# Depthwise 7x7 convolution, MLP block and windowed nearest-neighbour graph convolution

A Trainium2 kernel in raw Bass, and a series of changes to it. Each change is traced through the code, then its result is given.

The kernel runs in three phases, each engine having its own program and every cross-engine order coming from explicit semaphores. The first phase convolves 24 channels through four buffer pairs `toep[b]` and `xrow[b]`: Sync loads a channel, Vector's `duplicate` makes a shifted copy, TensorE multiplies into two PSUM banks per buffer, Scalar and Vector empty one bank each, and Sync stores the result to `conv_d`. The second phase runs 56 steps of layer normalisation and a GELU MLP with a residual, with four rotating buffers for loads and stores and banks 0 to 7 given to fixed roles. The third phase runs 28 iterations of seven windows each: it projects and normalises features, picks eight neighbours by distance, reduces over them, and adds a final projection to the residual. At the start Vector zeroes `toep[b]` and announces it through `toep_zeroed`; Pool zeroes `xrow[b]` and other buffers and announces them through `conv_zeroed` and `zeroed`.

## The inputs

The reference program's inputs, by name, type and shape:

~~~text
x: float32 [32, 24, 56, 56]
L0_conv_conv_w: float32 [24, 1, 7, 7]
L0_conv_conv_b: float32 [24]
L0_conv_ln_g: float32 [24]
L0_conv_ln_b: float32 [24]
L0_conv_w1: float32 [24, 96]
L0_conv_b1: float32 [96]
L0_conv_w2: float32 [96, 24]
L0_conv_b2: float32 [24]
L0_conv_layer_scale: float32 [24, 1, 1]
L1_conv_fc1_w: float32 [24, 24]
L1_conv_fc1_b: float32 [24]
L1_conv_fc1_s: float32 [24]
L1_conv_fc1_t: float32 [24]
L1_conv_ew: float32 [48, 48]
L1_conv_eb: float32 [48]
L1_conv_es: float32 [48]
L1_conv_et: float32 [48]
L1_conv_fc2_w: float32 [24, 48]
L1_conv_fc2_b: float32 [24]
L1_conv_fc2_s: float32 [24]
L1_conv_fc2_t: float32 [24]
~~~

## The kernel

This version passes the check below. Parts that the changes do not touch are left out, as marked.

~~~python
import concourse.bass as bass
import concourse.mybir as mybir
from contextlib import ExitStack
B, C, HW = 32, 24, 56
F = 4 * C
O = 2 * C
KS = 7
PAD = KS // 2
WS = 8
NN = WS * WS
NB = 8
NBP = 3
IMG = HW * HW
CHAN = C * IMG
G = 4
Q = B // (2 * G)
SR = WS
L = SR * HW
NS = HW // SR
NI = Q * NS
NSTEP = 2 * NI
WX = HW // WS
NBLK = 4
LB = L // NBLK
NU = NI * WX
W2 = HW // 2
NSH = (KS + 1) // 2
NCB = 4
ICH = B // 2
KC = 64 + HW
ZL = 2 * HW - 1
NEG = -16384.0
TAKEN = 2.0 ** 100
COLS = {}
# ... lines 35 to 44 left out
NCOL = _at
def build(nc, x, zfilt, params, out):
    F32, BF = mybir.dt.float32, mybir.dt.bfloat16
    ALU, ACT = mybir.AluOpType, mybir.ActivationFunctionType
    ctx = ExitStack()
    with ctx:
        def sb(name, shape, dt=F32):
            return ctx.enter_context(nc.sbuf_tensor(name, shape, dt))
        def sem(name):
            return ctx.enter_context(nc.semaphore(name))
        def at_least(eng, s, count):
            if isinstance(count, int) and count <= 0:
                return
            eng.wait_ge(s, count)
        conv_d = nc.dram_tensor("conv_d", (C, 2, HW, B, W2), F32, kind="Internal").ap()
        x1_d = nc.dram_tensor("x1_d", (NI, G, 2 * C, L), F32, kind="Internal").ap()
        par = sb("par", [128, NCOL])
        def P(name):
            a, n = COLS[name]
            return par[:, a:a + n]
        toep = [sb(f"toep{i}", [KC, NSH, KC]) for i in range(NCB)]
        xrow = [sb(f"xrow{i}", [KC, B, HW + 2 * PAD]) for i in range(NCB)]
        NBUF = 4
# ... lines 68 to 116 left out
        hq = sb("hq", [2 * O, 2, G, NN])
        gg = sb("gg", [2 * O, 2, G, NN])
        og = sb("og", [2 * O, 2, G, SR, WX, WS])
        bank = ctx.enter_context(nc.psum_tensor("bank", [128, 8, 512], F32))
        par_in, zeroed, mhalf_set, ready, lnb_dot, wq_set = sem("par_in"), sem("zeroed"), sem("mhalf_set"), sem("ready"), sem("lnb_dot"), sem("wq_set")
        conv_in = [sem(f"conv_in{i}") for i in range(NCB)]
        conv_dup, conv_zeroed, toep_zeroed = sem("conv_dup"), sem("conv_zeroed"), sem("toep_zeroed")
        conv_mm = sem("conv_mm")
        conv_evac_a, conv_evac_v = sem("conv_evac_a"), sem("conv_evac_v")
        conv_out = [sem(f"conv_out{i}") for i in range(NCB)]
        h_in = [sem(f"h_in{i}") for i in range(NBUF)]
        x_in = [sem(f"x_in{i}") for i in range(NBUF)]
        x1_out = [sem(f"x1_out{i}") for i in range(NBUF)]
        ctr_d, var_d, mm1_d, mm2_d = sem("ctr_d"), sem("var_d"), sem("mm1_d"), sem("mm2_d")
        sq_d, gelu_d, ve_d, pow_d, hn_d, x1_dn = (sem("sq_d"), sem("gelu_d"), sem("ve_d"), sem("pow_d"), sem("hn_d"),
                                                  sem("x1_dn"))
        hcs_d, rse_d, rb_d = sem("hcs_d"), sem("rse_d"), sem("rb_d")
        s = {}
        for name in ("fc1_mm", "y_done", "ysq_done", "norm_mm", "nv_done", "rn_done", "rne_done", "rn_mm", "rnt_done", "xa_done", "xasq_done",
# ... lines 136 to 138 left out
                     "geg_done", "og_done", "fc2_mm", "fc2_out", "fin_done"):
            s[name] = sem("g_" + name)
        x1t_in = [sem(f"x1t_in{i}") for i in range(2)]
        x1r_in = [sem(f"x1r_in{i}") for i in range(2)]
        final_out = [sem(f"final_out{i}") for i in range(2)]
        CL = ICH * W2
        block = ctx.enter_context(nc.Block())
        @block.sync
        def _(sp):
            sp.dma_start(par[:, :], params).then_inc(par_in, 16)
            def load_channel(c, b):
                sp.dma_start(xrow[b][0:HW, :, PAD:PAD + HW], x[:, c, :, :].rearrange("b h w -> h b w")
                             ).then_inc(conv_in[b], 16)
                for pi, po, s0, kx0 in ((0, 0, 0, 0), (1, 1, 0, 0), (1, 0, 0, 1), (0, 1, 1, 1)):
                    src = zfilt[c, kx0:KS, 0:HW]
                    n = (KS - kx0 + 1) // 2
                    band = bass.AP(tensor=src.tensor, offset=src.offset, ap=[[1, HW], [2 * ZL, n], [1, HW]])
                    sp.dma_start(toep[b][64 * pi:64 * pi + HW, s0:s0 + n, 64 * po:64 * po + HW], band
                                 ).then_inc(conv_in[b], 16)
            def store_channel(c, b):
                sp.wait_ge(conv_evac_a, c + 1)
                sp.wait_ge(conv_evac_v, c + 1)
                for p in range(2):
                    sp.dma_start(conv_d[c, p, :, :, :].rearrange("h b v -> h (b v)"), cvo[b][64 * p:64 * p + HW, :]
                                 ).then_inc(conv_out[b], 16)
            for b in range(NCB):
                sp.wait_ge(conv_zeroed, b + 1)
                sp.wait_ge(toep_zeroed, b + 1)
                load_channel(b, b)
            with sp.Fori(0, C // NCB - 1) as j:
                for b in range(NCB):
                    sp.wait_ge(conv_mm, NCB * j + (b + 1))
                    load_channel(NCB * j + (NCB + b), b)
                    store_channel(NCB * j + b, b)
            for b in range(NCB):
                store_channel(C - NCB + b, b)
            for b in range(NCB):
                sp.wait_ge(conv_out[b], 32 * (C // NCB))
            sp.wait_ge(zeroed, 1)
            def load_h(m, r):
                i, u = m // 2, r % 2
                q, st = i // NS, i % NS
                at_least(sp, ctr_d, m - NBUF + 1)
                for g in range(G):
                    sp.dma_start(ht[32 * g:32 * g + C, r, :].rearrange("c (p h v) -> c p h v", p=2, v=W2),
                                 conv_d[:, :, bass.ds((NS - 1) * SR - SR * st, SR), 8 * q + 2 * g + u, :]
                                 ).then_inc(h_in[r], 16)
            def load_x(m, r):
                i, u = m // 2, r % 2
                q, st = i // NS, i % NS
                at_least(sp, x1_dn, m - NBUF + 1)
                for g in range(G):
                    sp.dma_start(xt[32 * g:32 * g + C, r, :],
                                 x[8 * q + 2 * g + u, :, bass.ts(st, SR), :].rearrange("c h w -> c (h w)")
                                 ).then_inc(x_in[r], 16)
            def store_step(m, r):
                i, u = m // 2, r % 2
                sp.wait_ge(x1_dn, m + 1)
                for g in range(G):
                    sp.dma_start(x1_d[i, g, u * C:(u + 1) * C, :], x1o[32 * g:32 * g + C, r, :]).then_inc(x1_out[r], 16)
# ... lines 199 to 209 left out
            for r in range(NBUF):
                store_step(NSTEP - 2 * NBUF + r, r)
                load_x(NSTEP - NBUF + r, r)
            def load_iter(i, b):
                at_least(sp, s["fc1_mm"], 2 * (i - 1))
                for g in range(G):
                    sp.dma_start(x1t[32 * g:32 * g + C, b, :, :],
                                 x1_d[i, g, :, :].rearrange("(u c) l -> c u l", u=2)).then_inc(x1t_in[b], 16)
            def load_res(i, b):
                at_least(sp, s["fin_done"], 2 * (i - 1))
                for h in range(2):
                    sp.dma_start(x1r[64 * h:64 * h + 2 * C, b, :, :],
                                 x1_d[i, h:G:2, :, :].rearrange("g p l -> p g l")).then_inc(x1r_in[b], 16)
            def store_iter(i, b):
                q, st = i // NS, i % NS
                sp.wait_ge(s["fin_done"], 2 * (i + 1))
                for h in range(2):
                    for gp in range(2):
                        dst = out[bass.ds(8 * q + 4 * gp + 2 * h, 2), :, bass.ts(st, SR), :]
                        sp.dma_start(dst.rearrange("b c h w -> (b c) (h w)"), outs[64 * h:64 * h + 2 * C, b, gp, :]
                                     ).then_inc(final_out[b], 16)
            for r in range(NBUF):
                sp.wait_ge(x1_out[r], 16 * G * (NSTEP // NBUF - 1))
            sp.wait_ge(ctr_d, NSTEP)
            for b in range(2):
                load_iter(b, b)
            for r in range(NBUF):
                store_step(NSTEP - NBUF + r, r)
            for b in range(2):
                load_res(b, b)
            load_iter(2, 0)
            for r in range(NBUF):
                sp.wait_ge(x1_out[r], 16 * G * (NSTEP // NBUF))
            with sp.Fori(0, NI // 2 - 2) as j:
                for b in range(2):
                    load_iter(2 * j + (b + 3), 1 - b)
                    store_iter(2 * j + b, b)
                    load_res(2 * j + (b + 2), b)
# ... lines 248 to 252 left out
                store_iter(NI - 2 + b, b)
            for b in range(2):
                sp.wait_ge(final_out[b], 64 * (NI // 2))
        @block.gpsimd
        def _(pool):
            for b in range(NCB):
                nc.gpsimd.memset(xrow[b][:, :, :], 0.0).then_inc(conv_zeroed, 1)
            nc.gpsimd.memset(mhalf[:, :], -0.5).then_inc(mhalf_set, 1)
            nc.gpsimd.memset(rse[:, :, :, :, :], 0.0)
            nc.gpsimd.memset(rne[:, :, :, :], 1.0)
            for t in (ht, xt):
                last = nc.gpsimd.memset(t[:, :, :], 0.0)
            last.then_inc(zeroed, 1)
            nc.gpsimd.memset(xam[:, :, :, :, :, :], 0.0)
            nc.gpsimd.memset(pb[:, :, :, :, :], 0.0).then_inc(zeroed, 1)
            pool.wait_ge(mhalf_set, 1)
            def inv_std(m):
                pool.wait_ge(ve_d, m + 1)
                at_least(pool, rse_d, m)
                nc.gpsimd.tensor_tensor(rs[:, :], ve[:, :], mhalf[0:LB, 0:NBLK * G], ALU.pow).then_inc(pow_d, 1)
            inv_std(0)
            with pool.Fori(1, NSTEP) as m:
                inv_std(m)
            def inv_norm(i):
                pool.wait_ge(s["nv_done"], i + 1)
                at_least(pool, s["rne_done"], i)
                nc.gpsimd.tensor_tensor(rn[:, :], nv[:, :], mhalf[:, :], ALU.pow).then_inc(s["rn_done"], 1)
            def add_q(n, k):
                pool.wait_ge(s["q_done"], n + 1)
                pool.wait_ge(s["node_done"], n + 1)
                at_least(pool, s["geg_done"], n)
                nc.gpsimd.tensor_tensor(hq[:, :, :, :].rearrange("p h g i -> p h (g i)"),
                                        red9[:, :, :, :].rearrange("p h g i -> p h (g i)"),
                                        qs[:, k, :, :].rearrange("p g i -> p (g i)").unsqueeze(1).broadcast_to(
                                            [2 * O, 2, G * NN]), ALU.add).then_inc(s["addq_done"], 1)
            def some_onehot(n, k):
                for t in range(NB - NBP, NB):
                    last = nc.gpsimd.tensor_scalar(onehot[:, k, :, t, :], slot[:, k, :, :], float(t + 1 - 99), None,
                                                   ALU.is_equal)
                last.then_inc(s["onehot_pool"], 1)
            def scale_y(i, b, k):
                lo, hi = ((0, 4), (4, WX))[k]
                pool.wait_ge(s["rnt_done"], 2 * i + (k + 1))
                nc.gpsimd.tensor_tensor(xa[:, b, lo:hi, :, :].rearrange("p w u i -> p (w u i)"),
                                        rnt[:, lo:hi, :, :].rearrange("p w u i -> p (w u i)"),
                                        yb[:, b, lo:hi, :, :].rearrange("p w u i -> p (w u i)"), ALU.mult
                                        ).then_inc(s["xa_done"], 1)
            def add_x(i, b, old, gp):
                if gp == 0:
                    pool.wait_ge(x1r_in[b], 32 * (old + 1))
                pool.wait_ge(s["fc2_out"], 2 * i + (gp + 1))
                nc.gpsimd.tensor_tensor(outs[:, b, gp, :], outs[:, b, gp, :], x1r[:, b, gp, :], ALU.add
                                        ).then_inc(s["fin_done"], 1)
            def pool_slot(n, i, j, r, add=True, ahead1=True, pre=True, post=True):
                wx, b = r % WX, r // WX
                if pre and wx == 2:
# ... lines 309 to 336 left out
        def _(act):
            act.wait_ge(par_in, 16)
            def conv_leave(j, b):
                act.wait_ge(conv_mm, NCB * j + (b + 1))
                at_least(act, conv_out[b], 32 * j)
                nc.scalar.activation(cvo[b][:, 0:CL], bank[0:KC, 2 * b, 0:CL], ACT.Identity,
                                     bias=P("conv_b")[0:KC, bass.ds(NCB * j + b, 1)], scale=1.0
                                     ).then_inc(conv_evac_a, 1)
            for b in range(NCB):
                conv_leave(0, b)
            with act.Fori(1, C // NCB) as j:
                for b in range(NCB):
                    conv_leave(j, b)
            def square(m, r):
                act.wait_ge(ctr_d, m + 1)
                nc.scalar.activation(sq[:, :], bank[:, 0, 0:L], ACT.Square).then_inc(sq_d, 1)
                at_least(act, hn_d, m - NBUF + 1)
                nc.scalar.copy(hcs[:, r % NBUF, :], bank[:, 0, 0:L]).then_inc(hcs_d, 1)
            def gelu(m, r):
                for t in range(3):
                    act.wait_ge(mm1_d, 3 * m + (t + 1))
                    nc.scalar.activation(gl[:, t, :], bank[:, 3 + t, 0:L], ACT.Gelu, bias=b1s[:, t:t + 1], scale=1.0
                                         ).then_inc(gelu_d, 1)
            act.wait_ge(ready, 1)
            act.wait_ge(zeroed, 2)
            for m in range(3):
                square(m, m)
            for m in range(NBUF):
                square(m + 3, m + 3)
                gelu(m, m)
            with act.Fori(1, NSTEP // NBUF - 1) as j:
                for r in range(NBUF):
                    square(NBUF * j + (r + 3), r + 3)
                    gelu(NBUF * j + r, r)
            for m in range(NSTEP - NBUF, NSTEP):
                if m + 3 < NSTEP:
                    square(m + 3, m + 3)
                gelu(m, m)
            def make_y(i, b):
                for u in range(2):
                    act.wait_ge(s["fc1_mm"], 2 * i + (u + 1))
                    nc.scalar.activation(yb[:, b, :, u, :], bank[:, 6 + u, 0:L].rearrange("p (w i) -> p w i", w=WX), ACT.Identity, bias=c1[:, 0:1],
                                         scale=P("s1")).then_inc(s["y_done"], 1)
            def square_y(i, b):
                act.wait_ge(s["y_done"], 2 * (i + 1))
                nc.scalar.activation(sq2[:, :], yb[:, b, :, :, :].rearrange("p w u i -> p (w u i)"), ACT.Square).then_inc(s["ysq_done"], 1)
            def square_xa(i, b):
                act.wait_ge(s["xa_done"], 2 * (i + 1))
                nc.scalar.activation(sq2[:, :], xa[:, b, :, :, :].rearrange("p w u i -> p (w u i)"), ACT.Square).then_inc(s["xasq_done"], 1)
            def take_norm(i, k):
                lo, hi = ((0, 4), (4, WX))[k]
                act.wait_ge(s["rn_mm"], 2 * i + (k + 1))
                nc.scalar.copy(rnt[:, lo:hi, :, :].rearrange("p w u i -> p (w u i)"),
                               bank[:, 6 + k, 0:(hi - lo) * 2 * NN]).then_inc(s["rnt_done"], 1)
            def take_xb(i, b, u):
                act.wait_ge(s["half_mm"], 2 * i + (u + 1))
                nc.scalar.copy(xb[:, b, :, :, :].rearrange("p w u i -> p (w u i)")[:, u * L:(u + 1) * L],
                               bank[:, 6 + u, 0:L]).then_inc(s["xb_done"], 1)
            def spread_xa(i, b, g):
                at_least(act, s["dist_mm"], WX * (i - 1))
                nc.scalar.copy(xam[32 * g:32 * g + 32, b, :, :, g, :].rearrange("p w u i -> p (w u) i"),
                               xa[32 * g:32 * g + 32, b, :, :, :].rearrange("p w u i -> p (w u) i")
                               ).then_inc(s["xam_done"], 1)
            def fc2_leave(i, b, old, gp):
                act.wait_ge(s["fc2_mm"], 2 * (2 * i + (gp + 1)))
                if gp == 0:
                    at_least(act, final_out[b], 64 * old)
                nc.scalar.activation(outs[:, b, gp, :], bank[:, 6 + gp, 0:L], ACT.Identity, bias=c2[:, 0:1], scale=1.0
                                     ).then_inc(s["fc2_out"], 1)
            def split(n, k, part, waits, done):
                act.wait_ge(waits, n + 1)
                src = bank[:, 3, 0:G * O].rearrange("p (g o) -> p g o", g=G)
                for u in range(2):
                    last = nc.scalar.copy(pb[64 * u:64 * u + 64, k, part, :, u * O:(u + 1) * O],
                                          src[64 * u:64 * u + 64, :, :])
                last.then_inc(done, 1)
            def act_slot(n, i, j, r, gather=True, add=True, ahead1=True, ahead2=True, pre=True, post=True, early=True):
                wx, b = r % WX, r // WX
                if ahead1:
# ... lines 416 to 422 left out
                if ahead2:
                    act.wait_ge(s["mt_mm"], n + 3)
                    nc.scalar.copy(mts[:, :], bank[:, 4, 0:G * NN]).then_inc(s["mts_done"], 1)
                if ahead1:
# ... lines 427 to 431 left out
                if add:
                    act.wait_ge(s["addq_done"], n)
                    at_least(act, s["og_done"], n - 1)
                    nc.scalar.activation(gg[:, :, :, :], hq[:, :, :, :], ACT.Gelu, bias=gb[0:2 * O, 0:1], scale=1.0
                                         ).then_inc(s["geg_done"], 1)
                if gather:
                    act.wait_ge(s["self_mm"], n + 1)
                    at_least(act, s["addq_done"], n - 1)
                    nc.scalar.copy(qs[:, r % 2, :, :].rearrange("p g i -> p (g i)"), bank[0:2 * O, 5, G * NN:2 * G * NN]
                                   ).then_inc(s["q_done"], 1)
                if ahead2:
                    act.wait_ge(s["slot_mm"], n + 3)
                    at_least(act, s["onehot_done"], n + 1)
                    if NBP:
# ... lines 446 to 451 left out
                if pre and wx == 1:
                    take_norm(i + 1, 0)
                if pre and wx == 3:
                    take_xb(i + 1, (b + 1) % 2, 1)
                if post and wx in (4, 5):
                    fc2_leave(i - 1, (b + 1) % 2, j, wx - 4)
                if early and wx == 6:
                    make_y(i + 2, b)
            make_y(0, 0)
            square_y(0, 0)
            for k in range(2):
                take_norm(0, k)
            square_xa(0, 0)
            for u in range(2):
                take_xb(0, 0, u)
            for g in range(G):
                spread_xa(0, 0, g)
            act_slot(-2, -1, -1, 12, gather=False, add=False, ahead1=False, pre=False, post=False)
# ... lines 470 to 478 left out
                         early=i + 2 < NI)
            act_slot(NU, NI, 0, 0, gather=False, ahead1=False, ahead2=False, pre=False, post=False)
            for gp in range(2):
                fc2_leave(NI - 1, 1, NI // 2 - 1, gp)
        @block.vector
        def _(dve):
            for b in range(NCB):
                nc.vector.memset(toep[b][:, :, :], 0.0).then_inc(toep_zeroed, 1)
            def duplicate(j, b):
                dve.wait_ge(conv_in[b], 80 * (j + 1))
                nc.vector.tensor_copy(xrow[b][64:64 + HW, :, 0:HW + 2 * PAD - 1], xrow[b][0:HW, :, 1:HW + 2 * PAD]
                                      ).then_inc(conv_dup, 1)
            def conv_leave(j, b):
                dve.wait_ge(conv_mm, NCB * j + (b + 1))
                at_least(dve, conv_out[b], 32 * j)
                nc.vector.tensor_scalar(cvo[b][:, CL:2 * CL], bank[0:KC, 2 * b + 1, 0:CL],
                                        P("conv_b")[0:KC, bass.ds(NCB * j + b, 1)], None, ALU.add
                                        ).then_inc(conv_evac_v, 1)
            dve.wait_ge(par_in, 16)
            for b in range(NCB):
                duplicate(0, b)
            conv_leave(0, 0)
            def conv_round(j):
                for b in range(NCB):
                    duplicate(j, b)
                    if b < NCB - 1:
                        conv_leave(j - 1, b + 1)
                    else:
                        conv_leave(j, 0)
            conv_round(1)
            with dve.Fori(2, C // NCB) as j:
                conv_round(j)
            for b in range(1, NCB):
                conv_leave(C // NCB - 1, b)
            dve.wait_ge(lnb_dot, 1)
            nc.vector.tensor_tensor(b1s[:, :], bank[:, 6, 0:3], P("b1"), ALU.add)
            nc.vector.tensor_scalar(w1g[:, :, :].rearrange("p t m -> p (t m)"), P("w1"), P("ln_g"), None, ALU.mult)
            for t in range(3):
                nc.vector.tensor_tensor(w2s[:, t, :], P("w2")[:, 128 * t:128 * t + 128], P("ls_row"), ALU.mult)
            nc.vector.tensor_tensor(b2s[:, :], P("b2"), P("ls"), ALU.mult)
            nc.vector.scalar_tensor_tensor(c1[:, :], P("b1f"), P("s1"), P("t1"), ALU.mult, ALU.add)
            nc.vector.tensor_tensor(wp[:, :].rearrange("p (g o) -> p g o", g=G), P("wb").rearrange("p (g o) -> p g o", g=G),
                                    P("es_row").unsqueeze(1).broadcast_to([128, G, O]), ALU.mult)
# ... lines 522 to 529 left out
            nc.vector.tensor_copy(identb[:, :], P("ident"))
            nc.vector.tensor_scalar(nidentb[:, :], P("ident"), -1.0, None, ALU.mult)
            nc.vector.tensor_scalar(unmark[:, :], P("ident"), 1.0 / TAKEN, None, ALU.mult)
            nc.vector.tensor_copy(prefb[:, :], P("prefix"))
            nc.vector.tensor_copy(negb[:, :, :], P("negi").unsqueeze(1).broadcast_to([128, G, NN]))
            nc.vector.tensor_copy(i2b[:, :], P("i2")).then_inc(ready, 1)
            dve.wait_ge(ready, 1)
            dve.wait_ge(zeroed, 1)
            def add_eps(m):
                dve.wait_ge(var_d, m + 1)
                at_least(dve, pow_d, m)
                nc.vector.tensor_scalar(ve[:, :], bank[0:LB, 2, 0:NBLK * G], 1e-5, None, ALU.add).then_inc(ve_d, 1)
            def spread_std(m, r):
                dve.wait_ge(pow_d, m + 1)
                at_least(dve, rb_d, m - 1)
                nc.vector.tensor_copy(rse[:, r % 2, :, :, 0:C].rearrange("p k g c -> p (k g) c"),
                                      rs[:, :].unsqueeze(2).broadcast_to([LB, NBLK * G, C])).then_inc(rse_d, 1)
            def normalise(m, r):
                dve.wait_ge(rb_d, m + 1)
                dve.wait_ge(hcs_d, m + 1)
                at_least(dve, mm1_d, 3 * (m - 1))
                nc.vector.tensor_tensor(hn[:, r % 2, :], bank[:, 1, 0:L], hcs[:, r % NBUF, :], ALU.mult
                                        ).then_inc(hn_d, 1)
            def residual(m, r, old):
                dve.wait_ge(mm2_d, m + 1)
                dve.wait_ge(x_in[r % NBUF], 16 * G * (old + 1))
                at_least(dve, x1_out[r % NBUF], 16 * G * old)
                nc.vector.scalar_tensor_tensor(x1o[:, r % NBUF, :], bank[:, 6 + r % 2, 0:L], b2s[:, 0:1],
                                               xt[:, r % NBUF, :], ALU.add, ALU.add).then_inc(x1_dn, 1)
            def mlp_slot(m, r, old, first=False):
                end = NSTEP if isinstance(m, int) else 1 << 30
                now = m if isinstance(m, int) else 0
                if not first:
                    residual(m - 1, (r - 1) % NBUF, old)
                if now + 2 < end:
                    spread_std(m + 2, r)
                if now + 1 < end:
                    normalise(m + 1, r + 1)
                if now + 3 < end:
                    add_eps(m + 3)
# ... lines 570 to 575 left out
            for m in range(NBUF):
                mlp_slot(m, m, 0, first=m == 0)
            mlp_slot(NBUF, 0, 0)
            with dve.Fori(1, NSTEP // NBUF - 1) as j:
                for r in range(1, NBUF + 1):
                    mlp_slot(NBUF * j + r, r, j)
            for m in range(NSTEP - NBUF + 1, NSTEP):
                mlp_slot(m, m % NBUF, (m - 1) // NBUF)
            residual(NSTEP - 1, NBUF - 1, NSTEP // NBUF - 1)
            def norms(i):
                dve.wait_ge(s["norm_mm"], i + 1)
                at_least(dve, s["rn_done"], i)
                nc.vector.tensor_scalar(nv[:, :], bank[:, 6, 0:WX * G], 1e-24, None, ALU.max).then_inc(s["nv_done"], 1)
            def spread_norm(i):
                dve.wait_ge(s["rn_done"], i + 1)
                at_least(dve, s["rn_mm"], i)
                nc.vector.tensor_copy(rne[:, :, :, 0:C].rearrange("p w g c -> p (w g) c"),
                                      rn[:, :].unsqueeze(2).broadcast_to([128, WX * G, C])).then_inc(s["rne_done"], 1)
            def dist_of(t):
                return bank[:, 2, t * NN:(t + 1) * NN]
            def top8(k):
                for t in range(G):
                    nc.vector.max(t8[:, G * k + t, :], dist_of(t)).then_inc(s["t8_done"], 1)
            def mark8(n, k):
                for t in range(G):
                    nc.vector.match_replace(marked[:, k, t, :], t8[:, G * k + t, :], dist_of(t), TAKEN
                                            ).then_inc(s["mark_done"], 1)
            def make_onehot(n, k):
                dve.wait_ge(s["slot_done"], n + 1)
                for t in range(NB - NBP):
                    last = nc.vector.tensor_scalar(onehot[:, k, :, t, :], slot[:, k, :, :], float(t + 1 - 99), None,
                                                   ALU.is_equal)
                last.then_inc(s["onehot_done"], 1)
            def reduce(n, k, g, top8s=0):
                dve.wait_ge(s["gat_mm"], G * n + (g + 1))
                src = bank[0:2 * O, g % 2, :].rearrange("p (k i) -> p i k", k=NB)
                for h, op in enumerate((ALU.max, ALU.min)):
                    if h == 1:
                        at_least(dve, s["t8_done"], top8s)
                    nc.vector.tensor_reduce(red[:, k, h, g, :], src, axis=mybir.AxisListType.X, op=op
                                            ).then_inc(s["red_done"], 1)
            def with_self(n, k):
                dve.wait_ge(s["q_done"], n + 1)
                dve.wait_ge(s["red_done"], 2 * G * (n + 1))
                at_least(dve, s["addq_done"], n)
                for h, op in enumerate((ALU.max, ALU.min)):
                    last = nc.vector.tensor_tensor(red9[:, h, :, :].rearrange("p g i -> p (g i)"),
                                                   red[:, k, h, :, :].rearrange("p g i -> p (g i)"),
                                                   bank[0:2 * O, 5, 0:G * NN], op)
                last.then_inc(s["node_done"], 1)
            def best(n, i, wx, b, first):
                dve.wait_ge(s["geg_done"], n + 1)
                if wx == 0 and not first:
                    dve.wait_ge(s["fc2_mm"], G * (i - 1))
                nc.vector.tensor_tensor(og[:, b, :, :, wx, :],
                                        gg[:, 0, :, :].rearrange("p g (r c) -> p g r c", c=WS),
                                        gg[:, 1, :, :].rearrange("p g (r c) -> p g r c", c=WS), ALU.max
                                        ).then_inc(s["og_done"], 1)
            def dve_slot(n, i, r, gather=True, ahead1=True, ahead3=True, pre=True, first=False):
                wx, b = r % WX, r // WX
                if gather and not (first and r < 2):
# ... lines 637 to 655 left out
                    if not gather:
                        dve.wait_ge(s["t8_done"], G * (n + 4))
                if gather:
                    reduce(n, r % 2, 3, top8s=G * (n + 4) if ahead3 else 0)
                if ahead3:
                    mark8(n + 3, (r + 1) % 2)
            norms(0)
            spread_norm(0)
            for n in (-3, -2, -1):
                dve_slot(n, -1, n + 2 * WX, gather=False, ahead1=False, pre=False)
            make_onehot(0, 0)
            for n in range(3 * WX):
                dve_slot(n, n // WX, n % (2 * WX), first=n < 2 * WX)
            with dve.Fori(1, NI // 2 - 1) as j:
                for r in range(WX, 3 * WX):
                    dve_slot(2 * WX * j + r, 2 * j + r // WX, r % (2 * WX))
# ... lines 672 to 677 left out
        def _(pe):
            mm = nc.tensor.matmul
            def conv_channel(j, b):
                pe.wait_ge(conv_dup, NCB * j + (b + 1))
                at_least(pe, conv_evac_a, NCB * j + (b - NCB + 1))
                at_least(pe, conv_evac_v, NCB * j + (b - NCB + 1))
                for sh in range(NSH):
                    for ch in range(2):
                        last = mm(bank[0:KC, 2 * b + ch, 0:CL].rearrange("p (b v) -> p b v", v=W2), toep[b][:, sh, :],
                                  xrow[b][:, ICH * ch:ICH * (ch + 1), 2 * sh:2 * sh + HW - 1:2],
                                  start=sh == 0, stop=sh == NSH - 1)
                last.then_inc(conv_mm, 1)
            for b in range(NCB):
                conv_channel(0, b)
            with pe.Fori(1, C // NCB) as j:
                for b in range(NCB):
                    conv_channel(j, b)
            pe.wait_ge(par_in, 16)
            pe.wait_ge(conv_evac_v, C)
            pe.wait_ge(conv_evac_a, C)
            for t in range(3):
                last = mm(bank[:, 6, t:t + 1], P("w1")[:, 128 * t:128 * t + 128], P("ln_b"), start=True, stop=True)
            last.then_inc(lnb_dot, 1)
            pe.wait_ge(ready, 1)
            pe.wait_ge(zeroed, 1)
            def centre(m, r, old):
                pe.wait_ge(h_in[r % NBUF], 16 * G * (old + 1))
                at_least(pe, hcs_d, m)
                mm(bank[:, 0, 0:L].rearrange("c (h v p) -> c h v p", p=2, v=W2), P("center"),
                   ht[:, r % NBUF, :].rearrange("c (p h v) -> c h v p", p=2, v=W2)[:, ::-1, :, :], start=True, stop=True
                   ).then_inc(ctr_d, 1)
            def variance(m):
                pe.wait_ge(sq_d, m + 1)
                at_least(pe, ve_d, m)
                for k in range(NBLK):
                    last = mm(bank[0:LB, 2, G * k:G * k + G], sq[:, LB * k:LB * k + LB], P("mean4"), start=True, stop=True)
                last.then_inc(var_d, 1)
            def turn_std(m, r):
                pe.wait_ge(rse_d, m + 1)
                at_least(pe, hn_d, m)
                for k in range(NBLK):
                    last = mm(bank[:, 1, LB * k:LB * k + LB], rse[:, r % 2, k, :, :].rearrange("p g c -> p (g c)"),
                              P("ident")[0:LB, 0:LB], start=True, stop=True)
                last.then_inc(rb_d, 1)
            def expand(m, r):
                pe.wait_ge(hn_d, m + 1)
                for t in range(3):
                    at_least(pe, gelu_d, 3 * (m - 1) + (t + 1))
                    mm(bank[:, 3 + t, 0:L], w1g[:, t, :], hn[:, r % 2, :], start=True, stop=True).then_inc(mm1_d, 1)
            def contract(m, r):
                at_least(pe, x1_dn, m - 1)
                for t in range(3):
                    pe.wait_ge(gelu_d, 3 * m + (t + 1))
                    last = mm(bank[:, 6 + r % 2, 0:L], w2s[:, t, :], gl[:, t, :], start=t == 0, stop=t == 2)
                last.then_inc(mm2_d, 1)
            def mlp_slot(m, r, j, first=False):
                end = NSTEP if isinstance(m, int) else 1 << 30
                now = m if isinstance(m, int) else 0
                if not first:
                    contract(m - 1, r - 1)
                if now + 3 < end:
                    centre(m + 3, r + 3, j + (r + 3) // NBUF)
                expand(m, r)
                if now + 1 < end:
                    turn_std(m + 1, r + 1)
                if now + 3 < end:
                    variance(m + 3)
# ... lines 745 to 747 left out
            turn_std(0, 0)
            for m in range(NBUF):
                mlp_slot(m, m, 0, first=m == 0)
            with pe.Fori(1, NSTEP // NBUF - 1) as j:
                for r in range(NBUF):
                    mlp_slot(NBUF * j + r, r, j)
            for r in range(NBUF):
                mlp_slot(NSTEP - NBUF + r, r, NSTEP // NBUF - 1)
            contract(NSTEP - 1, NSTEP - 1)
            pe.wait_ge(x1_dn, NSTEP)
            pe.wait_ge(zeroed, 2)
            def fc1(i, b, old, u):
                if u == 0:
                    pe.wait_ge(x1t_in[b], 64 * (old + 1))
                at_least(pe, s["fc2_out"], 2 * (i - 2) + (u - 1))
                mm(bank[:, 6 + u, 0:L].rearrange("p (w r c) -> p w r c", w=WX, c=WS), P("fc1"),
                   x1t[:, b, u, :].rearrange("p (r w c) -> p w r c", w=WX, c=WS), start=True, stop=True
                   ).then_inc(s["fc1_mm"], 1)
            def norm(i):
                pe.wait_ge(s["ysq_done"], i + 1)
                for w in range(WX):
                    last = mm(bank[:, 6, G * w:G * w + G], sq2[:, 128 * w:128 * w + 128], P("norm4"), start=True, stop=True)
                last.then_inc(s["norm_mm"], 1)
            def turn_norm(i, windows):
                pe.wait_ge(s["rne_done"], i + 1)
                for w in windows:
                    last = mm(bank[:, 6 + w // 4, 128 * (w % 4):128 * (w % 4) + 128],
                              rne[:, w, :, :].rearrange("p g c -> p (g c)"), P("ident"), start=True, stop=True)
                    if w in (3, WX - 1):
                        last.then_inc(s["rn_mm"], 1)
            def halfsq(i, b, u, part):
                if part == 0:
                    at_least(pe, s["rnt_done"], 2 * (i + 1))
                    pe.wait_ge(s["xa_done"], 2 * (i + 1))
                    mm(bank[:, 6 + u, 0:L], P("chan"), xa[:, b, :, :, :].rearrange("p w u i -> p (w u i)")[:, L * u:L * u + L],
                       start=True, stop=False)
                else:
                    pe.wait_ge(s["xasq_done"], i + 1)
                    mm(bank[:, 6 + u, 0:L], P("halfsq"), sq2[:, L * u:L * u + L], start=False, stop=True
                       ).then_inc(s["half_mm"], 1)
            def fc2(i, b, g):
                if g == 0:
                    pe.wait_ge(s["og_done"], WX * (i + 1))
                    at_least(pe, s["xb_done"], 2 * (min(i + 3, NI) if isinstance(i, int) else i + 3))
                mm(bank[64 * (g % 2):64 * (g % 2) + 64, 6 + g // 2, 0:L], f2[0:2 * O, :],
                   og[:, b, g, :, :, :].rearrange("p r w c -> p (r w c)"), start=True, stop=True
                   ).then_inc(s["fc2_mm"], 1)
# ... lines 795 to 807 left out
            def project(n, i, b, wx):
                pe.wait_ge(s["y_done"], 2 * (i + 1))
                at_least(pe, s["lo_done"], n)
                both = yb[:, b, wx, :, :].rearrange("p u i -> p (u i)")
                mm(bank[:, 3, 0:G * O], both, wp[:, :], start=True, stop=False, skip_group_check=True
                   ).then_inc(s["p_mm"], 1)
            def subtract(n, k, part, waits, done):
                pe.wait_ge(waits, n + 1)
                for u in range(2):
                    last = mm(bank[:, 3, 0:G * O].rearrange("p (g o) -> p g o", g=G), nidentb[:, :],
                              pb[:, k, part, :, u * O:(u + 1) * O], start=False, stop=part == 1 and u == 1,
                              skip_group_check=True)
                last.then_inc(done, 1)
            def transpose(n, k):
                pe.wait_ge(s["mark_done"], G * (n + 1))
                at_least(pe, s["slot_done"], n)
                for gp in range(2):
                    last = mm(bank[:, 4, 128 * gp:128 * gp + 128],
                              marked[:, k, 2 * gp:2 * gp + 2, :].rearrange("p u j -> p (u j)"), unmark[:, :],
                              start=True, stop=True)
                last.then_inc(s["mt_mm"], 1)
            def ranks(n):
                pe.wait_ge(s["mts_done"], n + 1)
                mm(bank[:, 4, 256:512], prefb[:, :], mts[:, :], start=True, stop=True).then_inc(s["slot_mm"], 1)
            def gather(n, k, g):
                if g == 0:
# ... lines 834 to 842 left out
            def self_and_q(n, k, b, wx, groups):
                at_least(pe, s["node_done"], n)
                at_least(pe, s["q_done"], n)
                for g in groups:
# ... lines 847 to 852 left out
                    if g == G - 1:
                        last.then_inc(s["self_mm"], 1)
            def pe_slot(n, i, j, r, gath=True, ahead1=True, ahead2=True, ahead3=True, pre=True, post=True, early=True):
                wx, b, k = r % WX, r // WX, r % 2
                r2, r3 = (r + 2) % (2 * WX), (r + 3) % (2 * WX)
# ... lines 858 to 897 left out
                if early and wx == 6:
                    fc1(i + 2, b, j + 1, 1)
                if ahead2:
                    project(n + 2, i + (wx + 2) // WX, r2 // WX, r2 % WX)
                if ahead1:
                    gather(n + 1, 1 - k, 0)
                if pre and wx == 1:
                    turn_norm(i + 1, (2, 3))
                if pre and wx == 3:
                    halfsq(i + 1, bn, 1, 1)
            for u in range(2):
                fc1(0, 0, 0, u)
            norm(0)
            turn_norm(0, range(WX))
            for u in range(2):
                halfsq(0, 0, u, 0)
                halfsq(0, 0, u, 1)
            pe_slot(-3, -1, -1, 11, gath=False, ahead1=False, ahead2=False, pre=False, post=False)
            pe_slot(-2, -1, -1, 12, gath=False, ahead1=False, pre=False, post=False)
            pe_slot(-1, -1, -1, 13, gath=False, pre=False, post=False)
            for r in range(2 * WX):
                pe_slot(r, r // WX, 0, r, post=r >= WX)
            with pe.Fori(1, NI // 2 - 1) as j:
                for r in range(2 * WX):
                    pe_slot(2 * WX * j + r, 2 * j + r // WX, j, r)
# ... lines 923 to 928 left out
def kernel(**inputs):
# ... lines 930 to 935 left out
    def P(name):
        at, n = COLS[name]
        return par[:, at:at + n]
# ... lines 939 to 988 left out
    args = [nc.dram_tensor("in_" + n, v.shape, mb.dt.float32, kind="ExternalInput").ap() for n, v in arrays.items()]
    args.append(nc.dram_tensor("out0", (B, C, HW, HW), mb.dt.float32, kind="ExternalOutput").ap())
# ... lines 991 to 994 left out
~~~

## The check

Each version is built for the chip and then run in the instruction-level simulator with its race detector on. The run must end, and the outputs must be finite and agree with the reference within bounds. A version can fail by a data race (a PSUM bank conflict among them), a semaphore race, a deadlock, NaN or inf, wrong values, a read of memory that it has not written, or a refusal by the build. The simulator fills memory that was never written with NaN and refuses most reads of bytes that still belong to an earlier tile.

## Change 1, to the kernel above

~~~diff
--- before.py
+++ after.py
@@ -9,7 +9,7 @@
 WS = 8
 NN = WS * WS
 NB = 8
-NBP = 3
+NBP = 4
 IMG = HW * HW
 CHAN = C * IMG
 G = 4
@@ -256,7 +256,10 @@
         @block.gpsimd
         def _(pool):
             for b in range(NCB):
-                nc.gpsimd.memset(xrow[b][:, :, :], 0.0).then_inc(conv_zeroed, 1)
+                nc.gpsimd.memset(toep[b][:, :, :], 0.0)
+                nc.gpsimd.memset(xrow[b][:, :, 0:PAD], 0.0)
+                nc.gpsimd.memset(xrow[b][:, :, HW + PAD:HW + 2 * PAD], 0.0)
+                nc.gpsimd.memset(xrow[b][32:64, :, PAD:HW + PAD], 0.0).then_inc(conv_zeroed, 1)
             nc.gpsimd.memset(mhalf[:, :], -0.5).then_inc(mhalf_set, 1)
             nc.gpsimd.memset(rse[:, :, :, :, :], 0.0)
             nc.gpsimd.memset(rne[:, :, :, :], 1.0)
~~~

The change raises `NBP` from 3 to 4, adds Pool memsets of each `toep[b]` beside the Vector ones, and replaces the whole-buffer memset of `xrow[b]` with three partial ones. Two things are to be checked: whether the Pool and Vector memsets of `toep[b]` are ordered against each other, and whether the partial memsets, `load_channel` and `duplicate` together write every element of `xrow[b]` that `conv_channel` reads.

Pool's program begins with `nc.gpsimd.memset(toep[b][:, :, :], 0.0)` for b = 0, which carries no increment. Vector's program still begins with `nc.vector.memset(toep[b][:, :, :], 0.0).then_inc(toep_zeroed, 1)` for b = 0. Each writes all 120 partitions and all 4 * 120 = 480 elements of `toep[0]`, and neither engine executes a wait first. The two writes are unordered, a data race met at Vector's first instruction. Both store 0.0 and Sync waits for both engines before the band DMAs, so on a chip this pair alone would still leave zeros.

`xrow[b]` gets columns 0:3 and 59:62 zeroed on every partition and columns 3:59 on partitions 32 to 63. `load_channel` fills columns 3:59 of partitions 0 to 55, and `duplicate` fills columns 0:61 of 64 to 119. `conv_channel` reads columns 0 to 60, so coverage holds.

A second fault is that Pool's third and fourth memsets, which start at partitions 0 and 32, give partitions 32 to 47 to different Q7 cores without a wait, since a core's share of a memset is counted from the memset's start partition. It needs Pool's fourth instruction, so the `toep[0]` pair comes first.

Verdict: it fails with a data race.

Result: the version failed with a data race.

~~~text
RaceCondition: Single-core race (core 0)
WRITE(toep0) without proper synchronization with prior op WRITE(toep0) which is Pool instruction #5, but this WRITE is only synchronized with Pool instructions through #4.
Prior Instruction I-1114 :  PL Memset out=[dt.float32@toep0_set:[[480, 120], [1, 480]]] mode=Const constant=0 
Current Instruction I-3412 : DVE Memset out=[dt.float32@toep0_set:[[480, 120], [1, 480]]] mode=Const constant=0  update:S[toep_zeroed]++1
~~~

## Change 2, to the kernel above

~~~diff
--- before.py
+++ after.py
@@ -142,6 +142,7 @@
         x1r_in = [sem(f"x1r_in{i}") for i in range(2)]
         final_out = [sem(f"final_out{i}") for i in range(2)]
         CL = ICH * W2
+        EARLY = (0, 2)
         block = ctx.enter_context(nc.Block())
         @block.sync
         def _(sp):
@@ -230,10 +231,12 @@
                                      ).then_inc(final_out[b], 16)
             for r in range(NBUF):
                 sp.wait_ge(x1_out[r], 16 * G * (NSTEP // NBUF - 1))
-            sp.wait_ge(ctr_d, NSTEP)
-            for b in range(2):
-                load_iter(b, b)
+            sp.wait_ge(ctr_d, NSTEP - 2)
+            load_iter(0, 0)
             for r in range(NBUF):
+                if r == 2:
+                    sp.wait_ge(ctr_d, NSTEP)
+                    load_iter(1, 1)
                 store_step(NSTEP - NBUF + r, r)
             for b in range(2):
                 load_res(b, b)
@@ -368,14 +371,10 @@
                 for r in range(NBUF):
                     square(NBUF * j + (r + 3), r + 3)
                     gelu(NBUF * j + r, r)
-            for m in range(NSTEP - NBUF, NSTEP):
-                if m + 3 < NSTEP:
-                    square(m + 3, m + 3)
-                gelu(m, m)
-            def make_y(i, b):
+            def make_y(i, b, banks=(6, 7)):
                 for u in range(2):
                     act.wait_ge(s["fc1_mm"], 2 * i + (u + 1))
-                    nc.scalar.activation(yb[:, b, :, u, :], bank[:, 6 + u, 0:L].rearrange("p (w i) -> p w i", w=WX), ACT.Identity, bias=c1[:, 0:1],
+                    nc.scalar.activation(yb[:, b, :, u, :], bank[:, banks[u], 0:L].rearrange("p (w i) -> p w i", w=WX), ACT.Identity, bias=c1[:, 0:1],
                                          scale=P("s1")).then_inc(s["y_done"], 1)
             def square_y(i, b):
                 act.wait_ge(s["y_done"], 2 * (i + 1))
@@ -383,11 +382,11 @@
             def square_xa(i, b):
                 act.wait_ge(s["xa_done"], 2 * (i + 1))
                 nc.scalar.activation(sq2[:, :], xa[:, b, :, :, :].rearrange("p w u i -> p (w u i)"), ACT.Square).then_inc(s["xasq_done"], 1)
-            def take_norm(i, k):
+            def take_norm(i, k, banks=(6, 7)):
                 lo, hi = ((0, 4), (4, WX))[k]
                 act.wait_ge(s["rn_mm"], 2 * i + (k + 1))
                 nc.scalar.copy(rnt[:, lo:hi, :, :].rearrange("p w u i -> p (w u i)"),
-                               bank[:, 6 + k, 0:(hi - lo) * 2 * NN]).then_inc(s["rnt_done"], 1)
+                               bank[:, banks[k], 0:(hi - lo) * 2 * NN]).then_inc(s["rnt_done"], 1)
             def take_xb(i, b, u):
                 act.wait_ge(s["half_mm"], 2 * i + (u + 1))
                 nc.scalar.copy(xb[:, b, :, :, :].rearrange("p w u i -> p (w u i)")[:, u * L:(u + 1) * L],
@@ -457,10 +456,15 @@
                     fc2_leave(i - 1, (b + 1) % 2, j, wx - 4)
                 if early and wx == 6:
                     make_y(i + 2, b)
-            make_y(0, 0)
-            square_y(0, 0)
+            for m in range(NSTEP - NBUF, NSTEP):
+                if m + 3 < NSTEP:
+                    square(m + 3, m + 3)
+                gelu(m, m)
+                if m == NSTEP - 3:
+                    make_y(0, 0, banks=EARLY)
+                    square_y(0, 0)
             for k in range(2):
-                take_norm(0, k)
+                take_norm(0, k, banks=EARLY)
             square_xa(0, 0)
             for u in range(2):
                 take_xb(0, 0, u)
@@ -699,7 +703,7 @@
                 last = mm(bank[:, 6, t:t + 1], P("w1")[:, 128 * t:128 * t + 128], P("ln_b"), start=True, stop=True)
             last.then_inc(lnb_dot, 1)
             pe.wait_ge(ready, 1)
-            pe.wait_ge(zeroed, 1)
+            pe.wait_ge(zeroed, 2)
             def centre(m, r, old):
                 pe.wait_ge(h_in[r % NBUF], 16 * G * (old + 1))
                 at_least(pe, hcs_d, m)
@@ -751,27 +755,22 @@
             with pe.Fori(1, NSTEP // NBUF - 1) as j:
                 for r in range(NBUF):
                     mlp_slot(NBUF * j + r, r, j)
-            for r in range(NBUF):
-                mlp_slot(NSTEP - NBUF + r, r, NSTEP // NBUF - 1)
-            contract(NSTEP - 1, NSTEP - 1)
-            pe.wait_ge(x1_dn, NSTEP)
-            pe.wait_ge(zeroed, 2)
-            def fc1(i, b, old, u):
+            def fc1(i, b, old, u, banks=(6, 7)):
                 if u == 0:
                     pe.wait_ge(x1t_in[b], 64 * (old + 1))
                 at_least(pe, s["fc2_out"], 2 * (i - 2) + (u - 1))
-                mm(bank[:, 6 + u, 0:L].rearrange("p (w r c) -> p w r c", w=WX, c=WS), P("fc1"),
+                mm(bank[:, banks[u], 0:L].rearrange("p (w r c) -> p w r c", w=WX, c=WS), P("fc1"),
                    x1t[:, b, u, :].rearrange("p (r w c) -> p w r c", w=WX, c=WS), start=True, stop=True
                    ).then_inc(s["fc1_mm"], 1)
-            def norm(i):
+            def norm(i, banks=(6, 7)):
                 pe.wait_ge(s["ysq_done"], i + 1)
                 for w in range(WX):
-                    last = mm(bank[:, 6, G * w:G * w + G], sq2[:, 128 * w:128 * w + 128], P("norm4"), start=True, stop=True)
+                    last = mm(bank[:, banks[0], G * w:G * w + G], sq2[:, 128 * w:128 * w + 128], P("norm4"), start=True, stop=True)
                 last.then_inc(s["norm_mm"], 1)
-            def turn_norm(i, windows):
+            def turn_norm(i, windows, banks=(6, 7)):
                 pe.wait_ge(s["rne_done"], i + 1)
                 for w in windows:
-                    last = mm(bank[:, 6 + w // 4, 128 * (w % 4):128 * (w % 4) + 128],
+                    last = mm(bank[:, banks[w // 4], 128 * (w % 4):128 * (w % 4) + 128],
                               rne[:, w, :, :].rearrange("p g c -> p (g c)"), P("ident"), start=True, stop=True)
                     if w in (3, WX - 1):
                         last.then_inc(s["rn_mm"], 1)
@@ -905,10 +904,19 @@
                     turn_norm(i + 1, (2, 3))
                 if pre and wx == 3:
                     halfsq(i + 1, bn, 1, 1)
-            for u in range(2):
-                fc1(0, 0, 0, u)
-            norm(0)
-            turn_norm(0, range(WX))
+            pe.wait_ge(zeroed, 2)
+            for r in range(NBUF):
+                mlp_slot(NSTEP - NBUF + r, r, NSTEP // NBUF - 1)
+                if r == NBUF - 3:
+                    pe.wait_ge(hcs_d, NSTEP)
+                    pe.wait_ge(ve_d, NSTEP)
+                    for u in range(2):
+                        fc1(0, 0, 0, u, banks=EARLY)
+                if r == NBUF - 2:
+                    norm(0, banks=EARLY)
+            contract(NSTEP - 1, NSTEP - 1)
+            turn_norm(0, range(WX), banks=EARLY)
+            pe.wait_ge(x1_dn, NSTEP)
             for u in range(2):
                 halfsq(0, 0, u, 0)
                 halfsq(0, 0, u, 1)
~~~

The change moves the first iteration's `fc1` and `norm` into the last MLP steps and `turn_norm` to just after the last `contract`, on the banks in `EARLY`, and loads `x1t` slot 0 sooner. Two things are to be checked: whether `norms(0)` on Vector reads the bank that `norm(0)` writes, and whether banks 0 and 2 have had their last MLP reads before `fc1(0, 0, 0, u)` writes them.

On TensorE, `norm(0, banks=EARLY)` writes `bank[:, banks[0], G * w:G * w + G]` for seven windows, which is columns 0:28 of bank 0, and increments `norm_mm`. On Vector, `norms(0)` waits for `norm_mm` at 1 and then reads `bank[:, 6, 0:WX * G]`, columns 0:28 of bank 6. The diff does not touch that line. The last writer of bank 6 before it is `contract` for step 54, since `6 + r % 2` sends even steps there and step 55 goes to bank 7.

Bank 0 is last written by `centre` for step 55 and bank 2 by `variance` for step 55, both in slot 52. Before `fc1(0, 0, 0, u, banks=EARLY)`, TensorE waits for `hcs_d` and `ve_d` at `NSTEP` = 56, so Scalar's last copy from bank 0 and Vector's last `add_eps` from bank 2 are complete. That place holds.

The semaphores all reach their counts, so nothing stops. `nv` takes MLP sums instead of squared norms, `rn`, `rnt` and `xa` of iteration 0 are scaled wrongly, its windows choose wrong neighbours, and its outputs are wrong.

Verdict: it gives wrong values.

Result: the version gave wrong values.

~~~text
output 0 (32, 24, 56, 56): relative error 8.124e-02 (under 2e-2 is asked for); farthest at (0, 22, 1, 11): -1039.9803466796875 for -248.44195556640625
~~~

## Change 3, to the kernel above

~~~diff
--- before.py
+++ after.py
@@ -9,7 +9,7 @@
 WS = 8
 NN = WS * WS
 NB = 8
-NBP = 3
+NBP = 4
 IMG = HW * HW
 CHAN = C * IMG
 G = 4
@@ -120,7 +120,7 @@
         bank = ctx.enter_context(nc.psum_tensor("bank", [128, 8, 512], F32))
         par_in, zeroed, mhalf_set, ready, lnb_dot, wq_set = sem("par_in"), sem("zeroed"), sem("mhalf_set"), sem("ready"), sem("lnb_dot"), sem("wq_set")
         conv_in = [sem(f"conv_in{i}") for i in range(NCB)]
-        conv_dup, conv_zeroed, toep_zeroed = sem("conv_dup"), sem("conv_zeroed"), sem("toep_zeroed")
+        conv_dup, conv_zeroed = sem("conv_dup"), sem("conv_zeroed")
         conv_mm = sem("conv_mm")
         conv_evac_a, conv_evac_v = sem("conv_evac_a"), sem("conv_evac_v")
         conv_out = [sem(f"conv_out{i}") for i in range(NCB)]
@@ -163,7 +163,6 @@
                                  ).then_inc(conv_out[b], 16)
             for b in range(NCB):
                 sp.wait_ge(conv_zeroed, b + 1)
-                sp.wait_ge(toep_zeroed, b + 1)
                 load_channel(b, b)
             with sp.Fori(0, C // NCB - 1) as j:
                 for b in range(NCB):
@@ -256,7 +255,10 @@
         @block.gpsimd
         def _(pool):
             for b in range(NCB):
-                nc.gpsimd.memset(xrow[b][:, :, :], 0.0).then_inc(conv_zeroed, 1)
+                nc.gpsimd.memset(toep[b][:, :, :], 0.0)
+                nc.gpsimd.memset(xrow[b][:, :, 0:PAD], 0.0)
+                nc.gpsimd.memset(xrow[b][:, :, HW + PAD:HW + 2 * PAD], 0.0)
+                nc.gpsimd.memset(xrow[b][32:64, :, PAD:HW + PAD], 0.0).then_inc(conv_zeroed, 1)
             nc.gpsimd.memset(mhalf[:, :], -0.5).then_inc(mhalf_set, 1)
             nc.gpsimd.memset(rse[:, :, :, :, :], 0.0)
             nc.gpsimd.memset(rne[:, :, :, :], 1.0)
@@ -482,8 +484,7 @@
                 fc2_leave(NI - 1, 1, NI // 2 - 1, gp)
         @block.vector
         def _(dve):
-            for b in range(NCB):
-                nc.vector.memset(toep[b][:, :, :], 0.0).then_inc(toep_zeroed, 1)
+            dve.wait_ge(par_in, 16)
             def duplicate(j, b):
                 dve.wait_ge(conv_in[b], 80 * (j + 1))
                 nc.vector.tensor_copy(xrow[b][64:64 + HW, :, 0:HW + 2 * PAD - 1], xrow[b][0:HW, :, 1:HW + 2 * PAD]
@@ -494,7 +495,6 @@
                 nc.vector.tensor_scalar(cvo[b][:, CL:2 * CL], bank[0:KC, 2 * b + 1, 0:CL],
                                         P("conv_b")[0:KC, bass.ds(NCB * j + b, 1)], None, ALU.add
                                         ).then_inc(conv_evac_v, 1)
-            dve.wait_ge(par_in, 16)
             for b in range(NCB):
                 duplicate(0, b)
             conv_leave(0, 0)
~~~

The change raises `NBP` to 4, moves the zeroing of `toep[b]` from Vector to Pool, drops `toep_zeroed`, and zeroes `xrow[b]` in three pieces. Two things are to be checked: whether the pieces, `load_channel` and `duplicate` write all of `xrow[b]` that `conv_channel` reads, and whether `conv_zeroed` orders every Pool memset of `toep[b]` and `xrow[b]` before the DMAs of `load_channel`.

The memsets zero columns 0:3 and 59:62 of `xrow[b]` on all 120 partitions and columns 3:59 on partitions 32 to 63. `load_channel` writes columns 3:59 of partitions 0 to 55, `duplicate` columns 0:61 of 64 to 119. `conv_channel` reads columns 0 to 6 + 54 = 60, so everything read is written.

`conv_zeroed` is incremented by the fourth memset of each round. That instruction completes when all eight Q7 cores are done, each core working in order, so Sync's wait covers all four.

What decides lies between the memsets. Core k serves partitions 16k to 16k + 15 of each of these memsets, counted from the memset's start partition. The third starts at partition 0, so core 2 writes partitions 32 to 47. The fourth, on `xrow[b][32:64, :, PAD:HW + PAD]`, starts at 32, so core 0 writes those same 16 partitions. The Trainium skill ("GPSIMD Engine Reference") states that consecutive Pool instructions are no barrier between cores: core 0 goes on once its own share is finished. No wait separates the lines. The columns differ, but two cores writing one 16-partition block at once is a hazard on trn2 and a data race here.

Verdict: it fails with a data race.

Result: the version failed with a data race.

~~~text
RaceCondition: Serialization hazard (Pool instruction with Q7 core 2 writing SBUF partitions 32-47 then Pool instruction with Q7 core 0 writing SBUF partitions 32-47): the earlier instruction is Pool instruction #7 and engine Pool is only synchronized with Pool instructions through #4 when the current instruction issues; two Q7 cores both reading, or both writing, the same 16 SBUF partitions at the same time can corrupt data and hang the Pool engine (seen on trn2 hardware). Make the Pool engine wait for the earlier instruction's completion before it issues the current one.
Earlier instruction:
I-1112 :  PL Memset out=[dt.float32@xrow0_set+59:[[1984, 120], [62, 32], [1, 3]]] mode=Const constant=0 
Current instruction:
[cut]
~~~

## Change 4, to the kernel above

~~~diff
--- before.py
+++ after.py
@@ -120,7 +120,7 @@
         bank = ctx.enter_context(nc.psum_tensor("bank", [128, 8, 512], F32))
         par_in, zeroed, mhalf_set, ready, lnb_dot, wq_set = sem("par_in"), sem("zeroed"), sem("mhalf_set"), sem("ready"), sem("lnb_dot"), sem("wq_set")
         conv_in = [sem(f"conv_in{i}") for i in range(NCB)]
-        conv_dup, conv_zeroed, toep_zeroed = sem("conv_dup"), sem("conv_zeroed"), sem("toep_zeroed")
+        conv_dup = sem("conv_dup")
         conv_mm = sem("conv_mm")
         conv_evac_a, conv_evac_v = sem("conv_evac_a"), sem("conv_evac_v")
         conv_out = [sem(f"conv_out{i}") for i in range(NCB)]
@@ -146,6 +146,7 @@
         @block.sync
         def _(sp):
             sp.dma_start(par[:, :], params).then_inc(par_in, 16)
+            sp.wait_ge(zeroed, 1)
             def load_channel(c, b):
                 sp.dma_start(xrow[b][0:HW, :, PAD:PAD + HW], x[:, c, :, :].rearrange("b h w -> h b w")
                              ).then_inc(conv_in[b], 16)
@@ -162,8 +163,6 @@
                     sp.dma_start(conv_d[c, p, :, :, :].rearrange("h b v -> h (b v)"), cvo[b][64 * p:64 * p + HW, :]
                                  ).then_inc(conv_out[b], 16)
             for b in range(NCB):
-                sp.wait_ge(conv_zeroed, b + 1)
-                sp.wait_ge(toep_zeroed, b + 1)
                 load_channel(b, b)
             with sp.Fori(0, C // NCB - 1) as j:
                 for b in range(NCB):
@@ -174,7 +173,7 @@
                 store_channel(C - NCB + b, b)
             for b in range(NCB):
                 sp.wait_ge(conv_out[b], 32 * (C // NCB))
-            sp.wait_ge(zeroed, 1)
+            sp.wait_ge(zeroed, 2)
             def load_h(m, r):
                 i, u = m // 2, r % 2
                 q, st = i // NS, i % NS
@@ -256,7 +255,9 @@
         @block.gpsimd
         def _(pool):
             for b in range(NCB):
-                nc.gpsimd.memset(xrow[b][:, :, :], 0.0).then_inc(conv_zeroed, 1)
+                nc.gpsimd.memset(toep[b][:, :, :], 0.0)
+                last = nc.gpsimd.memset(xrow[b][:, :, :], 0.0)
+            last.then_inc(zeroed, 1)
             nc.gpsimd.memset(mhalf[:, :], -0.5).then_inc(mhalf_set, 1)
             nc.gpsimd.memset(rse[:, :, :, :, :], 0.0)
             nc.gpsimd.memset(rne[:, :, :, :], 1.0)
@@ -358,7 +359,7 @@
                     nc.scalar.activation(gl[:, t, :], bank[:, 3 + t, 0:L], ACT.Gelu, bias=b1s[:, t:t + 1], scale=1.0
                                          ).then_inc(gelu_d, 1)
             act.wait_ge(ready, 1)
-            act.wait_ge(zeroed, 2)
+            act.wait_ge(zeroed, 3)
             for m in range(3):
                 square(m, m)
             for m in range(NBUF):
@@ -482,8 +483,7 @@
                 fc2_leave(NI - 1, 1, NI // 2 - 1, gp)
         @block.vector
         def _(dve):
-            for b in range(NCB):
-                nc.vector.memset(toep[b][:, :, :], 0.0).then_inc(toep_zeroed, 1)
+            dve.wait_ge(par_in, 16)
             def duplicate(j, b):
                 dve.wait_ge(conv_in[b], 80 * (j + 1))
                 nc.vector.tensor_copy(xrow[b][64:64 + HW, :, 0:HW + 2 * PAD - 1], xrow[b][0:HW, :, 1:HW + 2 * PAD]
@@ -498,16 +498,13 @@
             for b in range(NCB):
                 duplicate(0, b)
             conv_leave(0, 0)
-            def conv_round(j):
+            with dve.Fori(1, C // NCB) as j:
                 for b in range(NCB):
                     duplicate(j, b)
                     if b < NCB - 1:
                         conv_leave(j - 1, b + 1)
                     else:
                         conv_leave(j, 0)
-            conv_round(1)
-            with dve.Fori(2, C // NCB) as j:
-                conv_round(j)
             for b in range(1, NCB):
                 conv_leave(C // NCB - 1, b)
             dve.wait_ge(lnb_dot, 1)
@@ -534,7 +531,7 @@
             nc.vector.tensor_copy(negb[:, :, :], P("negi").unsqueeze(1).broadcast_to([128, G, NN]))
             nc.vector.tensor_copy(i2b[:, :], P("i2")).then_inc(ready, 1)
             dve.wait_ge(ready, 1)
-            dve.wait_ge(zeroed, 1)
+            dve.wait_ge(zeroed, 2)
             def add_eps(m):
                 dve.wait_ge(var_d, m + 1)
                 at_least(dve, pow_d, m)
@@ -699,7 +696,7 @@
                 last = mm(bank[:, 6, t:t + 1], P("w1")[:, 128 * t:128 * t + 128], P("ln_b"), start=True, stop=True)
             last.then_inc(lnb_dot, 1)
             pe.wait_ge(ready, 1)
-            pe.wait_ge(zeroed, 1)
+            pe.wait_ge(zeroed, 2)
             def centre(m, r, old):
                 pe.wait_ge(h_in[r % NBUF], 16 * G * (old + 1))
                 at_least(pe, hcs_d, m)
@@ -755,7 +752,7 @@
                 mlp_slot(NSTEP - NBUF + r, r, NSTEP // NBUF - 1)
             contract(NSTEP - 1, NSTEP - 1)
             pe.wait_ge(x1_dn, NSTEP)
-            pe.wait_ge(zeroed, 2)
+            pe.wait_ge(zeroed, 3)
             def fc1(i, b, old, u):
                 if u == 0:
                     pe.wait_ge(x1t_in[b], 64 * (old + 1))
~~~

The change moves the `toep` memsets to Pool, replaces `conv_zeroed` and `toep_zeroed` with one added increment of `zeroed`, and folds `conv_round(1)` into the loop. Two things are to be checked: whether `sp.wait_ge(zeroed, 1)` orders all memsets of `toep` and `xrow` before the first `load_channel`, and whether `conv_leave(j - 1, b + 1)` waits for correct counts when the loop starts at 1.

Pool runs eight memsets, `toep[b]` then `xrow[b]` for b = 0 to 3, and `last.then_inc(zeroed, 1)` belongs to the eighth. The Trainium skill ("GPSIMD Engine Reference") states that a Pool instruction completes only when all eight Q7 cores have finished. Each core takes instructions in order, so `zeroed` at 1 means all eight memsets have landed. Sync executes `sp.wait_ge(zeroed, 1)` ahead of the first `load_channel`. The `ht`/`xt` and `pb` increments become the second and third, and the later waits rise to 2 and 3 with them.

At j = 1, `conv_leave(j - 1, b + 1)` waits for `conv_mm` at 2, 3 and 4, the counts of channels 1 to 3. Its `conv_out` count is 32 * 0 = 0, which a semaphore meets from the start. `conv_leave(j, 0)` waits for `conv_mm` at 5 and `conv_out[0]` at 32, the two stores of channel 0. The loop makes five trips, so evacuations number 1 + 5 * 4 + 3 = 24, which matches `pe.wait_ge(conv_evac_v, C)`.

Verdict: it passes the check.

Result: the version passed the check.

## Change 5, on top of change 4

~~~diff
--- before.py
+++ after.py
@@ -359,7 +359,7 @@
                     nc.scalar.activation(gl[:, t, :], bank[:, 3 + t, 0:L], ACT.Gelu, bias=b1s[:, t:t + 1], scale=1.0
                                          ).then_inc(gelu_d, 1)
             act.wait_ge(ready, 1)
-            act.wait_ge(zeroed, 3)
+            act.wait_ge(zeroed, 2)
             for m in range(3):
                 square(m, m)
             for m in range(NBUF):
@@ -494,7 +494,6 @@
                 nc.vector.tensor_scalar(cvo[b][:, CL:2 * CL], bank[0:KC, 2 * b + 1, 0:CL],
                                         P("conv_b")[0:KC, bass.ds(NCB * j + b, 1)], None, ALU.add
                                         ).then_inc(conv_evac_v, 1)
-            dve.wait_ge(par_in, 16)
             for b in range(NCB):
                 duplicate(0, b)
             conv_leave(0, 0)
~~~

The change lowers Scalar's wait on `zeroed` from 3 to 2 and deletes the Vector wait on `par_in` just before the first `duplicate` calls. Two things are to be checked: whether Scalar's writes to `xam` and `pb` in `spread_xa` and `split` are ordered after Pool's memsets of them, and whether a wait on `par_in` still precedes Vector's first read of `par` in `conv_leave`.

Pool's third increment of `zeroed` is on the memset of `pb`, which follows the memset of `xam`. A Pool instruction completes when all eight Q7 cores are done and each core works in order, so a count of 3 covers both buffers. Scalar now waits only for 2. TensorE, however, executes `pe.wait_ge(zeroed, 3)` before `fc1(0, 0, 0, u)`, and that matmul increments `fc1_mm` when it completes. Scalar's `make_y(0, 0)` waits for `fc1_mm` at 1 and then 2. The calls of `spread_xa(0, 0, g)` and every `act_slot` come after `make_y(0, 0)` in Scalar's program, and nothing that Scalar runs before it calls `split`. Their writes therefore follow the memsets through TensorE. Before `make_y`, `square` and `gelu` write `sq`, `hcs` and `gl`, not `xam` or `pb`.

Vector's program opens with `dve.wait_ge(par_in, 16)`, which the diff leaves. `par_in` receives 16 from the single `params` DMA, so the wait ends when all of `par` has landed. `conv_leave(0, 0)`, which reads `P("conv_b")`, stands behind it and behind four `duplicate` calls that touch only `xrow`. The deleted wait asked for a count already reached.

Verdict: it passes the check.

Result: the version passed the check.
